# A change to a kernel

A Trainium2 kernel in raw Bass. Each change is traced through the code before it is run; then its result is given, and at the end why.

## The inputs

From the reference program:

~~~python
kernel_name = 'mk_gps_d1_gnn_r8_bf3e38'
~~~

The reference program's inputs, by name, type and shape:

~~~text
x: float32 [1250, 768]
src: int32 [21250]
dst: int32 [21250]
L0_gnn_norm_g: float32 [768]
L0_gnn_norm_b: float32 [768]
L0_gnn_W1: float32 [768, 768]
L0_gnn_a_src1: float32 [4, 192]
L0_gnn_a_dst1: float32 [4, 192]
L0_gnn_b1: float32 [768]
L0_gnn_W2: float32 [768, 192]
L0_gnn_a_src2: float32 [2, 96]
L0_gnn_a_dst2: float32 [2, 96]
L0_gnn_b2: float32 [192]
L0_gnn_Wu: float32 [960, 768]
L0_gnn_bu: float32 [768]
L0_mix_qkv_w: float32 [768, 2304]
L0_mix_qkv_b: float32 [2304]
L0_mix_proj_w: float32 [768, 768]
L0_mix_proj_b: float32 [768]
L0_mix_fc1_w: float32 [768, 3072]
L0_mix_fc1_b: float32 [3072]
L0_mix_fc2_w: float32 [3072, 768]
L0_mix_fc2_b: float32 [768]
L0_mix_ln1_w: float32 [768]
L0_mix_ln1_b: float32 [768]
L0_mix_ln2_w: float32 [768]
L0_mix_ln2_b: float32 [768]
L0_ffn_router_w: float32 [4, 768]
L0_ffn_router_b: float32 [4]
L0_ffn_w1: float32 [4, 768, 1536]
L0_ffn_b1: float32 [4, 1536]
L0_ffn_w2: float32 [4, 1536, 768]
L0_ffn_b2: float32 [4, 768]
L0_ffn_ln_g: float32 [768]
L0_ffn_ln_b: float32 [768]
~~~

## The kernel

This version passes the check below. Parts that the changes do not touch are left out, as marked.

~~~python
from contextlib import ExitStack
import concourse.bass as bass
from concourse import mybir
N = 1250
D = 768
TP = 125
NT = N // TP
CH = 418
NCH = 3
NS = CH * NCH
CHUNKS = ((0, 416), (416, 416), (832, 418))
CP = 416
P = 128
# ... lines 14 to 57 left out
NV1 = sum(k for _, k in VROWS)
NV2 = sum(k for _, k in VROWS2)
# ... lines 60 to 85 left out
JOB0 = [NCH * n for n in BEFORE]
# ... lines 87 to 90 left out
STEPS1, STEPS = NT * H1, NT * (H1 + H2)
QJOBS = NCH * KT
# ... lines 93 to 95 left out
def up_order(group):
    if group == 0:
        return [(b, c) for c in range(NCH) for b in range(SIZES[group])]
    if seven(group):
        return [(0, 0), (1, 1), (0, 2), (1, 0), (0, 1), (1, 2)]
    return [(b, c) for b in range(SIZES[group]) for c in range(NCH)]
# ... lines 102 to 112 left out
def chunk_of(t):
    last = (t + 1) * TP - 1
    return max(c for c, (a, n) in enumerate(CHUNKS) if a <= last)
# ... lines 116 to 135 left out
def gps_layer(nc, A, out):
    ctx = ExitStack()
    with ctx:
# ... lines 139 to 164 left out
        follow("pool_first", ("zsel_ok", 1), ("z_zero", 4), ("s_split", 2 * PAIRS[-1]))
# ... lines 166 to 174 left out
        def at(name, value):
            return sem(name), value + kept.get(name, (name, 0))[1]
        def sb(name, shape, dt, stack=ctx):
            return stack.enter_context(nc.sbuf_tensor(name, shape, dt))
# ... lines 179 to 187 left out
        xq_d = dram("xq_d", (2, P, HW, CP), fp32)
# ... lines 189 to 191 left out
        ident = sb("ident", [P, P], fp32)
# ... lines 193 to 201 left out
        S = sb("S", [TP, NT, 8], fp32)
# ... lines 203 to 223 left out
        def area(*groups):
            made, size = {}, 0
            widest = []
            for g in groups:
                n = sum(_bytes(s, d) for _, s, d in g)
# ... lines 229 to 238 left out
        RZ = area([("zsel", [P, KT, P], f32r)], [("spare", [P, D], fp32)])
        zsel = RZ["zsel"]
        def pages(tag, ks):
            return [(f"{tag}_{h}{k}", page, f32r) for k in ks for h in ("hi", "lo")]
        RX = area([("X_hi", [P, KT, N], f32r), ("X_lo", [P, KT, N], f32r)],
# ... lines 244 to 247 left out
                  [(f"md{q}_", [TP, N], fp32) for q in range(2)] + [(f"PT{q}_", [TP, N], fp32) for q in range(2)]
                  + [("G2_", [TP, NT, H2, C2 + 1], fp32), ("ssb2_", [TP, H2, N], fp32), ("rr0_", [TP, N], fp32)],
                  [("X2", [TP, NT - EARLY, D], fp32)] + [(f"cen{q}", [TP, D], fp32) for q in range(2)])
        RT = area([("TOK", [TP, NT, D], fp32)],
# ... lines 252 to 257 left out
        RM = area([("iota", [TP, NS], fp16), ("D1z", [TP, TP], fp16), ("identb", [TP, TP], bf16), ("Zs", [TP, 2 * CH + TP], bf16)]
# ... lines 259 to 263 left out
                  + [(f"S1h{q}_", [TP, NS], bf16) for q in range(RING)] + [(f"D1h{q}_", [TP, TP], bf16) for q in range(RING)]
# ... lines 265 to 272 left out
                  + [(f"T_{k}", [P, HW, CP], f32r) for k in ("hi1", "lo1", "hi2")],
                  [(f"h{k}{b}_", [P, N], f32r) for b in range(2) for k in ("h", "l")] + [("tr0_", [P, CH], fp32)]
                  + [(f"h{k}", [P, N], f32r) for k in ("h2", "l2", "h3")])
        RW = area(pages("wu", range(KT)),
                  [(f"sm{q}", [TP, N], fp32) for q in range(3)] + [("ssb", [TP, H1, N], fp32)],
                  [(f"sm{q}_", [TP, N], fp32) for q in range(3)] + [("out2_0", [TP, H2 * C2], fp32), ("out2_1", [TP, H2 * C2], fp32),
# ... lines 279 to 283 left out
                  + [(f"T_{k}", [P, HW, CP], f32r) for k in ("lo2", "hi3", "lo3")] + [("cp0", [P, CP], fp32)],
# ... lines 285 to 287 left out
                  + [("T_lo2_", [P, HW, CP], f32r), ("qs0", [P, HW, CP], fp32), ("qs1", [P, HW, CP], fp32)],
                  pages("dw___", range(2)) + [("b2r___", [TP, D], fp32), ("tr1___", [P, CH], fp32), ("tr2___", [P, CH], fp32)]
                  + [("xq0", [P, HW, CP], fp32), ("xq1", [P, HW, CP], fp32)])
# ... lines 291 to 305 left out
        X_hi, X_lo, TOK, G, TK = RX["X_hi"], RX["X_lo"], RT["TOK"], RT["G"], RT["TK"]
# ... lines 307 to 316 left out
        cp = [RW["cp0"][:], RZ["spare"][:, 0:CP]]
        ln_g, ln_b = RW["b2r"][:], RZ["spare"][0:TP, :]
        def quarter(r, d):
            return [X_[:, HW * r:HW * r + HW, CHUNKS[d][0]:CHUNKS[d][0] + CP] for X_ in (X_hi, X_lo)]
# ... lines 321 to 323 left out
        X = [(X_hi[:, k, :], X_lo[:, k, :]) for k in range(KT)]
        pa = ctx.enter_context(nc.psum_tensor("pa", [P, 4, 512], fp32))
        pb = ctx.enter_context(nc.psum_tensor("pb", [P, 4, 512], fp32))
# ... lines 327 to 348 left out
        def sums(i):
            return (pa[:, 3, :], pb[:, 0 if i < STEPS1 else 3, :])[i % 2]
        def early_sums(s):
            return pb[0:TP, s, :]
        def apply_banks(r):
            return ((pb[:, 2, :], pb[:, 3, :]), (pa[:, 0, :], pa[:, 3, :]))[r % 2]
        def project_slot(t):
            return (pb[0:TP, 0:2, 0:HD2], pa[0:TP, 1:3, 0:HD2])[t % 2]
        def q_slot(r):
            return (r - QLAST + 2) % QRING
        def down_slot(group, t):
            if group == LASTS[0]:
                return wide(pa, t % 2)
            return wide((pa, pa, pb, pb)[t % 4], t % 2)
# ... lines 363 to 366 left out
        def edge_sums(t):
            return pb if t == 1 else pa
        def graph_slot(u):
            return wide(pa if u >= NT - XFIRST - 1 and (u - NT + XFIRST) % 2 else pb, 0)
        def out2_bank(t):
            return (pb[0:C2, 2, :], pa[0:C2, 0, :])[t == NT - 1]
        def layer_bank(t):
            return (pb[0:TP, 1, :], pa[0:TP, 3, :])[t == NT - 1]
# ... lines 375 to 382 left out
        def _(sp):
# ... lines 384 to 597 left out
        def _(pe):
# ... lines 599 to 609 left out
            def six_transposes(bank4, bank2, src):
                for m in range(KT):
                    last = nc.tensor.transpose(six(bank4, bank2, m), src[:, m * P:(m + 1) * P], ident[0:TP, 0:TP])
# ... lines 613 to 617 left out
            for k in range(2):
                last = nc.tensor.matmul(pb[0:NT, 2, k * P:k * P + NEP], RM["cmm"][:, k, :], ident[0:NEP, 0:NEP], start=True, stop=True)
            last.then_inc(sem("e_bb"), 1)
            pe.wait_ge(*at("s_f", 1))
            for v in range(2):
                for half in range(2):
                    last = nc.tensor.transpose(pb[0:TP, 1, (2 * v + half) * EW:(2 * v + half) * EW + NEP],
                                               RM["ef"][:, v, half * TP:(half + 1) * TP], ident[0:NEP, 0:NEP])
# ... lines 626 to 628 left out
            nc.tensor.transpose(pb[:, 0, 0:NV1], vst[0:NV1, 0:P], ident[0:NV1, 0:NV1])
            nc.tensor.transpose(pb[:, 0, P:P + NV2], vst[0:NV2, P:2 * P], ident[0:NV2, 0:NV2])
            nc.tensor.transpose(pb[0:C2, 0, 2 * P:2 * P + 2], vst[0:2, 2 * P:2 * P + C2], ident[0:2, 0:2]).then_inc(sem("v_tr"), 1)
            pe.wait_ge(*at("e_bc", 1))
            nc.tensor.matmul(pb[0:1, 3, 0:NT], RM["bc"][:, 0:1], ident[0:NT, 0:NT], start=True, stop=True)
            nc.tensor.matmul(pb[0:1, 3, 16:16 + NT], RM["bc"][:, 2:3], ident[0:NT, 0:NT], start=True, stop=True)
# ... lines 635 to 642 left out
            def edge_counts(t):
# ... lines 644 to 648 left out
                for c in range(NCH):
# ... lines 650 to 655 left out
                with pe.Fori(0, turns[t][0]) as p:
                    for q in range(RING):
                        pe.wait_ge(*at(f"oh{q}", p + turns[t][1] + 1 if t else p + 1))
                        for c in range(NCH):
                            last = nc.tensor.matmul(acc[0:TP, c, 0:CH], RM[f"D1h{q}"][:], RM[f"S1h{q}"][:, c * CH:(c + 1) * CH],
                                                    start=False, stop=True, skip_group_check=True)
                        last.then_inc(sem(f"oh_used{q}"), 1)
                nc.tensor.matmul(acc[0:TP, NCH - 1, 0:2], RM["D1z"][:], RM["iota"][:, 0:2], start=False, stop=True,
                                 skip_group_check=True).then_inc(sem("e_acc"), 1)
            def x_transposes(u):
                pe.wait_ge(*at("ln_xn", u + 1))
                if u:
                    pe.wait_ge(*at("x_ev", u))
                else:
                    pe.wait_ge(*at("e_sb", XFIRST))
                six_transposes(pb[:, 3, :], pb[:, 2, :], TOK[:, u, :]).then_inc(sem("x_tr"), 1)
            def graph_product(u, between=lambda k: None):
                pe.wait_ge(*at("x_lo", u + 1))
                if u == NT - XFIRST - 1:
                    pe.wait_ge(*at("e_sb", NT))
                if u:
                    pe.wait_ge(*at("wt_ev", u if u < NT - XFIRST - 1 else u - 1))
                token_tile(graph_slot(u), u, X, wu, [PG_WU + k for k in range(KT)], between).then_inc(sem("wt_mm"), 1)
            def constant_row():
                pe.wait_ge(*at("c0_w", KT))
                for c in range(2):
                    last = nc.tensor.matmul(pa[0:TP, 2 + c, 0:HD2], ones[:, 0:TP], RE["c0w"][:, c * HD2:(c + 1) * HD2], start=True, stop=True)
                last.then_inc(sem("c0_mm"), 1)
            pe.wait_ge(*at("bnd", 1))
            pe.wait_ge(*at("c_const", 4))
            turns_of(0)
            for t in range(NT):
                edge_counts(t)
                for u in x_tiles(t):
                    x_transposes(u)
                    if u:
                        graph_product(u - 1, lambda k: {1: turns_of, 3: turns_before}.get(k, lambda n: None)(t + 1))
                    else:
                        turns_of(t + 1)
                        turns_before(t + 1)
            for u in range(NT - XFIRST, NT):
                x_transposes(u)
                if u == NT - XFIRST:
                    pe.wait_ge(*at("e_sb", NT))
                graph_product(u - 1)
            graph_product(NT - 1)
            def spread_columns(bank, scores, heads):
                for h in range(heads):
                    last = nc.tensor.transpose(bank[:, h * TP:(h + 1) * TP], scores[:, h:h + 1].broadcast_to([TP, TP]), ident[0:TP, 0:TP])
                return last
            def half_tile(n, used=0):
                c, t = unit(n)
                cols, bank = columns(t), pb[0:TP, 2 + n % 2, 0:HD2]
                for k, ((xh_, xl_), (wh_, wl_)) in enumerate(zip(X, w1)):
                    if n == 0:
                        pe.wait_ge(*at("bw_split", PG_W1 + k + 1))
                    for q, (x_, w_) in enumerate(((xh_, wh_), (xh_, wl_), (xl_, wh_))):
                        last = nc.tensor.matmul(bank, x_[:, cols], w_[:, c * HD2:(c + 1) * HD2],
                                                start=(k == 0 and q == 0), stop=(k == KT - 1 and q == 2))
                    if k < used:
                        last.then_inc(sem("x_used"), 1)
                last.then_inc(sem("g_mm"), 1)
            def spread(n):
                pe.wait_ge(*at("g_s", n + 1))
                if n >= 2:
                    pe.wait_ge(*at("ssb_ev", n - 1))
                c, t = unit(n)
                spread_columns(pb[0:TP, n % 2, :], S[:, t, 2 * c:2 * c + 2], 2).then_inc(sem("ssb_mm"), 1)
            pe.wait_ge(*at("x_ev", NT))
            for n in range(2 * NT):
                if n >= 2:
                    pe.wait_ge(*at("g_ev", n - 1))
                half_tile(n, used=2 if n == 2 * NT - 1 else 0)
                if n == 0:
                    constant_row()
                if n == 1:
                    pe.wait_ge(*at("wt_ev", NT))
                    pe.wait_ge(*at("c0_ev", 1))
                if n >= 1:
                    spread(n - 1)
            def weights_back(i):
                pe.wait_ge(*at("at_ex", i + 1))
                for q, (a, b) in enumerate(GROUPS):
                    if i:
                        pe.wait_ge(*at("at_ev" if q else "at_e0", 2 * (i - 1) + q if q else i))
                    for j in range(a, b):
                        last = nc.tensor.transpose(pa[0:TP, q, (j - a) * TP:(j - a + 1) * TP], sm[i % 3][:, columns(j)], ident[0:TP, 0:TP])
                    last.then_inc(sem("at_tr"), 1)
            def weights_back_part(s, part):
                i = STEPS1 + s
                if part:
                    pe.wait_ge(*at("at_ex", i + 1))
                    nc.tensor.transpose(pb[0:TP, 2 + s, 0:TP], sm[i % 3][:, columns(NT - 1)], ident[0:TP, 0:TP]).then_inc(sem(f"tb{s}"), 1)
                    return
                pe.wait_ge(*at(f"xa{s}", 1))
                for q, (a, b) in enumerate(GROUPS):
                    pe.wait_ge(*at("at_ev" if q else "at_e0", 2 * (i - 1) + q if q else i))
                    for j in range(a, min(b, NT - 1)):
                        last = nc.tensor.transpose(pa[0:TP, q, (j - a) * TP:(j - a + 1) * TP], sm[i % 3][:, columns(j)], ident[0:TP, 0:TP])
                    last.then_inc(sem("at_tr"), 1)
            def gather_part(s, part, between=lambda j: None):
                i = STEPS1 + s
                if part:
                    pe.wait_ge(*at(f"ev{s}", 1))
                    j = NT - 1
                    nc.tensor.matmul(early_sums(s)[:, P:P + C2 + 1], RX[f"PT{i % 2}"][:, columns(j)], RX["G2"][:, j, s, :], start=True, stop=True,
                                     skip_group_check=True).then_inc(sem("at_o"), 1)
                    return
                pe.wait_ge(*at("at_e0", i + 1))
                pe.wait_ge(*at("at_ev", 2 * i + 2))
                pe.wait_ge(*at("at_n", STEPS1))
                pe.wait_ge(*at("ssb2_ev", NT - 1))
                for j in range(NT - 1):
                    between(j)
                    nc.tensor.matmul(early_sums(s)[:, 0:C2 + 1], RX[f"PT{i % 2}"][:, columns(j)], RX["G2"][:, j, s, :],
                                     start=(j == 0), stop=(j == NT - 2), skip_group_check=True)
            def gather(i, between=lambda j: None):
                layer, t, h = step_of(i)
                pe.wait_ge(*at("at_e0", i + 1))
                pe.wait_ge(*at("at_ev", 2 * i + 2))
                if i >= 2:
                    pe.wait_ge(*at("at_n", i - 1))
                n = C1 + 1 if layer == 1 else C2 + 1
                for j in range(NT):
                    between(j)
                    rows = G[:, j, h, :] if layer == 1 else RX["G2"][:, j, h, :]
# ... lines 782 to 787 stand in the diff
                    pe.wait_ge(*at("o1_lo", t))
                six_transposes(pb[:, 2, :], pb[:, 3, :], RX[f"out1_{t % 2}"][:]).then_inc(sem("o1_tr"), 1)
            def last_back(part):
                t = NT - 1
                pe.wait_ge(*at("at_n", H1 * (t + 1) - 1 + part))
                if part == 0:
                    pe.wait_ge(*at("o1_lo", t))
                for m in blocks_of(part):
                    last = nc.tensor.transpose(six(pb[:, 2, :], pb[:, 3, :], m), RX[f"out1_{t % 2}"][:, m * P:(m + 1) * P], ident[0:TP, 0:TP])
                last.then_inc(sem("o1_tr"), 1)
            def second_layer(t):
                pe.wait_ge(*at("o1_lo", t + 1))
                pe.wait_ge(*at("bw_split", PG_W2 + 2))
                if t:
                    pe.wait_ge(*at("ssb2_ev", t))
                layer_products(t, range(KT)).then_inc(sem("h2_mm"), 1)
            def layer_products(t, blocks):
                for m in blocks:
                    for x_, n in ((RX["o1h"], 2 * C1), (RX["o1l"], C1)):
                        last = nc.tensor.matmul(layer_bank(t)[:, 0:n], x_[:, m, 0:TP], RE[f"w2c{m // 4}"][:, m % 4, 0:n],
                                                start=(m == 0 and n == 2 * C1), stop=(m == KT - 1), skip_group_check=True)
                return last
            def spread2(t):
                pe.wait_ge(*at("g2_s", t + 1))
                pe.wait_ge(*at("h2_ev", t + 1))
                spread_columns(layer_bank(t), S2[:, t, :], H2).then_inc(sem("ssb2_mm"), 1)
            def out2_back(t):
                pe.wait_ge(*at("at_n", STEPS1 + H2 * (t + 1)))
                if 0 < t < NT - 1:
                    pe.wait_ge(*at("o2_lo", t))
                for g in range(H2):
                    last = nc.tensor.transpose(out2_bank(t)[:, g * P:g * P + TP], RW[f"out2_{t % 2}"][:, g * C2:(g + 1) * C2], ident[0:TP, 0:TP])
                last.then_inc(sem("o2_tr"), 1)
            def out2_wu(t):
                pe.wait_ge(*at("o2_lo", t + 1))
                pe.wait_ge(*at("bw_split", PG_WB + H2))
                if t:
                    pe.wait_ge(*at("xg_ev", t))
                for g in range(H2):
                    xh_, xl_ = RW[f"o2h{t % 2}"], RW[f"o2l{t % 2}"]
                    for n, (x_, w_) in enumerate(((xh_, wbp[g][0]), (xh_, wbp[g][1]), (xl_, wbp[g][0]))):
                        for c in range(2):
                            last = nc.tensor.matmul(pb[0:TP, c, 0:HD2], x_[:, g, 0:TP], w_[:, c * HD2:(c + 1) * HD2],
                                                    start=(g == 0 and n == 0), stop=(g == H2 - 1 and n == 2))
                last.then_inc(sem("wb_mm"), 1)
            pe.wait_ge(*at("g_one", 1))
            weights_back(0)
            spread(2 * NT - 1)
            weights_back(1)
            gather(0)
            pe.wait_ge(*at("ssb_ev", 2 * NT))
            gather(1)
            for i in range(2, STEPS1):
                every(i, 10, H1, spread2)
                weights_back(i)
                if i == STEPS1 - 1:
                    second_layer(NT - 2)
                    gather(i - 1, lambda j: spread2(NT - 2) if j == NT // 2 else None)
                elif i > 2:
                    gather(i - 1)
                every(i, 5, H1, out1_back)
                if i < STEPS1 - 1:
                    every(i, 7, H1, second_layer)
            gather(STEPS1 - 1, lambda j: last_back(0) if j == NT // 2 else None)
            weights_back_part(0, 0)
            last_back(1)
            pe.wait_ge(*at("o1_lo", NT))
            layer_products(NT - 1, blocks_of(0))
            pe.wait_ge(*at("o1_lo", NT + 1))
            layer_products(NT - 1, blocks_of(1)).then_inc(sem("h2_mm"), 1)
            pe.wait_ge(*at("g2_one", 1))
            gather_part(0, 0, lambda j: spread2(NT - 1) if j == NT // 2 else None)
            weights_back_part(1, 0)
            weights_back_part(0, 1)
# ... lines 862 to 871 stand in the diff
                every(i - STEPS1, 4, H2, out2_back)
                every(i - STEPS1, 6, H2, out2_wu)
            def mix_back(t):
                pe.wait_ge(*at("xs_a", t + 1))
                if t:
                    pe.wait_ge(*at("xm_ev", t))
                six_transposes(pa[:, 1, :], pa[:, 2, :], normed(t)[:]).then_inc(sem("xm_tr"), 1)
            def kv_product(n):
                g, t = divmod(n, NT)
                pe.wait_ge(*at("k_ok", n + 1))
                for m in range(3):
                    last = nc.tensor.matmul(pa[:, 3 if g == 0 else 0, m * (P + 2):(m + 1) * (P + 2)], RT[f"kt{n % 2}"][:, m * P:(m + 1) * P],
                                            RT[f"vt{n % 2}"][:, m, :], start=(t == 0 and m == 0), stop=(t == NT - 1), skip_group_check=True)
                last.then_inc(sem("kvp"), 1)
            gather(STEPS - 1)
            mix_back(0)
            out2_back(NT - 2)
            out2_wu(NT - 3)
            out2_back(NT - 1)
            mix_back(1)
            out2_wu(NT - 2)
            for n in range(2 * NT):
                g, t = divmod(n, NT)
                if g == 0:
                    pe.wait_ge(*at("xm_lo", t + 1))
                if n == 1:
                    pe.wait_ge(*at("xg_ev", NT))
                if n >= 2:
                    pe.wait_ge(*at("kv_ev", n - 1))
                token_tile(wide(pb, (n + 1) % 2), t, X, kvw[g], [kv_page(g, k) for k in range(KT)]).then_inc(sem("kv_mm"), 1)
                if n == 0:
                    out2_wu(NT - 1)
                if n:
                    kv_product(n - 1)
                if n + 2 < NT:
                    mix_back(n + 2)
            def q_job(r):
                c, m = divmod(r, KT)
                o, w = CHUNKS[c]
                if r >= 2:
                    pe.wait_ge(*at("q_e", r - 1))
                for kk in range(KT):
                    if r == 0:
                        pe.wait_ge(*at("bw_split", PG_Q + kk + 1))
                    (wh_, wl_), (xh_, xl_) = wq[kk], X[kk]
                    for n, (w_, x_) in enumerate(((wh_, xh_), (wh_, xl_), (wl_, xh_))):
                        last = nc.tensor.matmul(pb[:, r % 2, 0:w], w_[:, m * P:(m + 1) * P], x_[:, o:o + w],
                                                start=(kk == 0 and n == 0), stop=(kk == KT - 1 and n == 2))
                last.then_inc(sem("qg_mm"), 1)
            def q_parts(r):
                w = CHUNKS[r // KT][1]
                return RT[f"q_hi{q_slot(r)}"][:, 0:w], RT[f"q_lo{q_slot(r)}"][:, 0:w]
            def q_sum(r):
                c, m = divmod(r, KT)
                w = CHUNKS[c][1]
                qh, ql = q_parts(r)
                pe.wait_ge(*at("q_lo", r + 1))
                for n, (w_, x_) in enumerate(((RE["kd_hi"], qh), (RE["kd_hi"], ql), (RE["kd_lo"], qh))):
                    last = nc.tensor.matmul(pa[0:NHEAD, 1 + c % 2, 0:w], w_[:, m, :], x_, start=(m == 0 and n == 0), stop=(m == KT - 1 and n == 2))
                last.then_inc(sem("q_den"), 1)
            def q_apply(r):
                c, m = divmod(r, KT)
                w = CHUNKS[c][1]
                qh, ql = q_parts(r)
                num, den = apply_banks(r)
                if r >= 2:
# ... lines 938 to 946 stand in the diff
            pe.wait_ge(*at("kv_ev", 2 * NT))
            q_job(0)
            kv_product(2 * NT - 1)
            for r in range(1, QRING + 1):
                q_job(r)
                if r == 3:
                    pe.wait_ge(*at("mats", 1))
                    q_sum(0)
                if r >= 3:
                    q_sum(r - 2)
            for r in range(QLAST):
                q_apply(r)
                if r + QRING + 1 < QJOBS:
                    q_job(r + QRING + 1)
                if r + QRING - 1 < QJOBS:
                    q_sum(r + QRING - 1)
            def project(t):
                pe.wait_ge(*at("att", KT * (chunk_of(t) + 1)))
                if t == 0:
                    pe.wait_ge(*at("q_e", QJOBS))
                if t == 1:
                    pe.wait_ge(*at("z_ok", NCH))
                if t >= 2:
                    pe.wait_ge(*at("l_x1", t - 1))
                token_tile(project_slot(t), t, X, wp, [PG_PJ + k for k in range(KT)]).then_inc(sem("pj_mm"), 1)
            def tile_back(t):
                pe.wait_ge(*at("l_xh", t + 1))
                if t < 2:
                    pe.wait_ge(*at("att", QJOBS - 1 + t))
                else:
                    pe.wait_ge(*at("l_ev", t - 1))
                six_transposes(*apply_banks(t), RM[f"xl{t % 2}"]).then_inc(sem("l_tr"), 1)
            for t in range(3):
                project(t)
                q_apply(QLAST + 2 * t)
                q_apply(QLAST + 2 * t + 1)
            for t in range(3, NT):
                project(t)
                for u in {3: (0, 1)}.get(t, (t - 2,)):
                    tile_back(u)
            def back_to_features(src, t):
                return six_transposes(pb[:, 2 * (t % 2), :], pb[:, 2 * (t % 2) + 1, :], src)
            def up_job(group, b, c, j):
                o, n = CHUNKS[c]
                wh_, wl_ = uw[slot_of(group, b)]
                pe.wait_ge(*at("bw_split", up_page(group, b) + 1))
                if j >= 4:
                    pe.wait_ge(*at("up_act", j - 3))
                if group in LASTS and c == 1:
                    pe.wait_ge(*at("t_hi", T_HIGHS * (1 + LASTS.index(group))))
                for kk in range(KT):
                    for q, (w_, x_) in enumerate(((wh_, X_hi), (wh_, X_lo), (wl_, X_hi))):
                        last = nc.tensor.matmul(pb[:, (j - JOB0[group]) % 4, 0:n], w_[:, kk, :], x_[:, kk, o:o + n],
                                                start=(kk == 0 and q == 0), stop=(kk == KT - 1 and q == 2))
                last.then_inc(sem("up_mm"), 1)
            def down_job(group, t):
                if down_before(group, t) >= 0:
                    pe.wait_ge(*at("dn_acc", down_before(group, t) + 1))
                if t == 2:
                    pe.wait_ge(*at("up_act", JOB0[group + 1]))
                pe.wait_ge(*at("h_lo", hidden_of(group, chunk_of(t))))
                token_tile(down_slot(group, t), t, [(hb_hi[k], hb_lo[k]) for k in range(SIZES[group])], dw,
                           [down_page(group, k) for k in range(SIZES[group])]).then_inc(sem("dn_mm"), 1)
            def half_product(bank, slot, half, right, fresh):
                wh_, wl_ = uw[slot]
                xh_, xl_ = right
                for kk in range(HW):
                    for q, (w_, x_) in enumerate(((wh_, xh_), (wh_, xl_), (wl_, xh_))):
                        last = nc.tensor.matmul(pb[:, bank, 0:CP], w_[:, HW * half + kk, :], x_[:, kk, :], start=(fresh and kk == 0 and q == 0),
                                                stop=(kk == HW - 1 and q == 2), skip_group_check=True)
                last.then_inc(sem("up_mm"), 1)
            def whole_product(b):
                o, n = CHUNKS[2]
                wh_, wl_ = uw[b]
                for kk in range(KT):
                    for q, (w_, x_) in enumerate(((wh_, X_hi), (wh_, X_lo), (wl_, X_hi))):
                        last = nc.tensor.matmul(pb[:, 3, 0:n], w_[:, kk, :], x_[:, kk, o:o + n],
                                                start=(kk == 0 and q == 0), stop=(kk == KT - 1 and q == 2))
                last.then_inc(sem("up_mm"), 1)
            def seven_products(group):
                i, j, built = PAIRS[group], JOB0[group], T_STEPS * (1 + (group > MLP_GROUPS))
                T = [(T_hi[n], T_lo[n]) for n in range(3)]
                pe.wait_ge(*at("up_act", j))
                pe.wait_ge(*at("s_split", 2 * i + 1))
                half_product(0, 0, 0, quarter(0, 0), True)
                pe.wait_ge(*at("t_st", built - 6))
                pe.wait_ge(*at("bw_split", up_page(group, 1) + 1))
                half_product(1, 3, 1, T[0], True)
                pe.wait_ge(*at("u_cp", 3 * i + 1))
                half_product(0, 2, 0, T[1], False)
                half_product(2, 0, 1, quarter(1, 0), True)
                pe.wait_ge(*at("u_cp", 3 * i + 2))
                pe.wait_ge(*at("t_st", built))
                half_product(0, 3, 0, T[2], False)
                whole_product(0)
                pe.wait_ge(*at("s_split", 2 * i + 2))
                pe.wait_ge(*at("u_cp", 3 * i + 3))
                half_product(0, 1, 1, quarter(0, 1), False)
                pe.wait_ge(*at("c_sum", 3 * i + 2))
                half_product(1, 2, 1, quarter(1, 1), False)
                pe.wait_ge(*at("up_act", j + 3))
                whole_product(1)
            def group_jobs(group, hook=lambda n: None):
                if group not in FIRSTS:
                    pe.wait_ge(*at("dn_acc", NT * (group - 1) + 8))
                if seven(group):
                    seven_products(group)
                    return
                for n, (b, c) in enumerate(up_order(group)):
                    up_job(group, b, c, JOB0[group] + n)
                    hook(n)
            def first_group(n):
                if n == 0:
                    tile_back(NT - 2)
                if n == 1:
                    tile_back(NT - 1)
                    pe.wait_ge(*at("l_ev", NT - 1))
                    pe.wait_ge(*at("l_x", 7))
                if n == 3:
                    pe.wait_ge(*at("l_x", NT))
            pe.wait_ge(*at("l_x1", NT - 1))
            pe.wait_ge(*at("l_x", 4))
            group_jobs(0, first_group)
            for t in range(NT):
                down_job(0, t)
            for g in range(1, MLP_GROUPS):
                group_jobs(g)
                if g < MLP_GROUPS - 1:
                    for t in range(NT):
                        down_job(g, t)
# ... lines 1077 to 1082 stand in the diff
                pe.wait_ge(*at("y_xh", t + 1))
                if t >= 2:
                    pe.wait_ge(*at("y_ev", t - 1))
                last = back_to_features(TK[:, t, :], t)
                if t == NT - 2:
                    last = column_sums(pb[:, 2 * (t % 2) + 1, 2 * TP:], t)
                last.then_inc(sem("y_tr"), 1)
            def router():
                pe.wait_ge(*at("r_pool", 1))
                for m in range(KT):
                    o = VC["ffn_router_w"] + m
                    last = nc.tensor.matmul(pa[0:1, 0, 32:32 + EXP], pooled[:, m:m + 1], V[:, o:o + KT * (EXP - 1) + 1:KT],
                                            start=(m == 0), stop=(m == KT - 1))
                last.then_inc(sem("r_log"), 1)
            def column_sums(bank, t):
                for m in range(KT):
                    last = nc.tensor.matmul(bank[:, m:m + 1], TK[:, t, m * P:(m + 1) * P], ones[0:TP, 0:1], start=True, stop=True)
                return last
            def scaled_sums(bank, t):
                for m in range(KT):
                    nc.tensor.matmul(bank[:, m:m + 1], x2s[t % 3][:, m * P:(m + 1) * P], rs[:, 0, t:t + 1], start=(m == 0), stop=False,
                                     skip_group_check=True)
                return nc.tensor.matmul(bank[:, 0:KT], ones[0:TP, :], nm[:, t:t + 1].broadcast_to([TP, KT]), start=False, stop=True,
                                        skip_group_check=True)
            pe.wait_ge(*at("up_act", JOB0[MLP_GROUPS]))
            for t in range(NT):
                down_job(MLP_GROUPS - 1, t)
                if t >= 1:
                    norm_transposes(t - 1)
            norm_transposes(NT - 1)
            def first_expert_group(n):
                if n == 1:
                    pe.wait_ge(*at("r_gates", 1))
                    nc.tensor.matmul(pa[:, 0, 8:8 + TOPK], ones_row[:], rt[0:1, 20:20 + TOPK], start=True, stop=True
                                     ).then_inc(sem("r_gb"), 1)
                if n < 2:
# ... lines 1119 to 1124 stand in the diff
                else:
                    group_jobs(g)
                for t in range(NT):
                    down_job(g, t)
        @block.gpsimd
        def _(pool):
            ch = Chain(pool, sem("pool_chain"))
            g_ = nc.gpsimd
            zf = RE["c0w"][:].rearrange("p (m a n) -> p m a n", m=KT, a=2)
            for m in (ident, tri, RM["identb"], RM["Zs"]):
                g_.memset(m[:], 0.0)
            g_.memset(kdm[:], 1.0)
            g_.memset(zf, 0.0)
            g_.memset(ones[:], 1.0)
            g_.memset(ones_row[:], 1.0)
            for name, value in (("eps5", 1e-5), ("eps8", 1e-8), ("big", BIG), ("tiny", 1e-30)):
                g_.memset(V[:, VC[name]:VC[name] + 1], value)
            g_.memset(rt[:], -3e38)
            g_.memset(RM["ec"][:, 0:4 * EW].rearrange("p (v n) -> p v n", v=4)[:, :, NEP:EW], -1.0)
            ch.link(g_.memset(bdiag[:], 1.0))
            g_.affine_select(out=ident[:], in_=ident[:], compare_op=ALU.not_equal, fill=1.0, base=0,
                             pattern=[[-1, P]], channel_multiplier=1).then_inc(sem("cst"), 1)
            g_.affine_select(out=tri[:], in_=tri[:], compare_op=ALU.is_ge, fill=1.0, base=0,
                             pattern=[[-1, NT]], channel_multiplier=1).then_inc(sem("cst"), 1)
            ix, bc = RM["ix"], RM["bc"]
            g_.iota(ix[:, 0, :], pattern=[[1, NEP]], base=1, channel_multiplier=0, allow_small_or_imprecise_dtypes=True)
            g_.iota(ix[:, 1, :], pattern=[[-1, NEP]], base=NEP, channel_multiplier=0, allow_small_or_imprecise_dtypes=True)
            g_.iota(bc[:, 6:7], pattern=[[0, 1]], base=0, channel_multiplier=TP, allow_small_or_imprecise_dtypes=True)
            g_.iota(bc[:, 7:8], pattern=[[0, 1]], base=TP, channel_multiplier=TP, allow_small_or_imprecise_dtypes=True
                    ).then_inc(sem("e_ix"), 1)
            g_.iota(RM["iota"][:], pattern=[[1, NS]], base=0, channel_multiplier=0, allow_small_or_imprecise_dtypes=True
                    ).then_inc(sem("c_const"), 1)
            g_.memset(RM["D1z"][:], 0.0).then_inc(sem("c_const"), 1)
            for m in (RM["identb"][:], RM["Zs"][:, CH:CH + TP]):
                g_.affine_select(out=m, in_=m, compare_op=ALU.not_equal, fill=1.0, base=0,
                                 pattern=[[-1, TP]], channel_multiplier=1).then_inc(sem("c_const"), 1)
            blocks = bdiag[:].rearrange("p (a n) -> p a n", n=HD)
            ch.link(g_.affine_select(out=blocks, in_=blocks, compare_op=ALU.is_ge, fill=0.0, base=0,
                                     pattern=[[-HD, 2], [0, HD]], channel_multiplier=1))
            g_.affine_select(out=blocks, in_=blocks, compare_op=ALU.is_ge, fill=0.0, base=HD - 1,
                             pattern=[[HD, 2], [0, HD]], channel_multiplier=-1)
            ch.link(g_.affine_select(out=kdm[:], in_=kdm[:], compare_op=ALU.is_ge, fill=0.0, base=0,
                                     pattern=[[P, KT], [-HD, NHEAD]], channel_multiplier=1))
            ch.link(g_.affine_select(out=kdm[:], in_=kdm[:], compare_op=ALU.is_ge, fill=0.0, base=HD - 1,
                                     pattern=[[-P, KT], [HD, NHEAD]], channel_multiplier=-1))
            ch.link(g_.affine_select(out=zf, in_=zf, compare_op=ALU.not_equal, fill=1.0, base=0,
                                     pattern=[[-2, KT], [-1, 2], [0, HD]], channel_multiplier=1))
            g_.tensor_copy(zsel[:].rearrange("p m (a n) -> p m a n", a=2), zf).then_inc(sem("zsel_ok"), 1)
            def split(i, hi, lo, src):
                pool.wait_ge(*at(f"bw_in{i % NRAW}", page_landed(i)))
                ch.link(g_.tensor_copy(hi, src))
                g_.tensor_tensor(lo, src, hi.bitcast(fp32), ALU.subtract).then_inc(sem("bw_split"), 1)
            def split_page(i, pair):
                split(i, pair[0][:], pair[1][:], raw[i % NRAW][:])
            pool.wait_ge(*at("x_tr", NT))
            pool.wait_ge(*at("xn_out", 32 * NT))
            g_.memset(G[:, :, :, C1:C1 + 1], 1.0).then_inc(sem("g_one"), 1)
            pool.wait_ge(*at("g_mm", 2 * NT))
            g_.memset(RX["G2"][:, :, :, C2:C2 + 1], 1.0).then_inc(sem("g2_one"), 1)
            pool.wait_ge(*at("sn", 2))
            pool.wait_ge(*at("ssb_mm", 2 * NT))
            for k in range(2):
                pool.wait_ge(*at("at_st", 3 + 2 * k))
                i, n = PG_W2 + k, (4, 2)[k]
                w = RE[f"w2c{k}"]
                split(i, w[:, :, 0:C1], w[:, :, C1:2 * C1], raw[i % NRAW][:, 0:n * C1].rearrange("p (k n) -> p k n", n=C1))
# ... lines 1191 to 1208 left out
            for q in range(2):
                for k in ("hi", "lo"):
                    last = g_.memset(RE[f"z_{k}{q}"][:].bitcast(fp32), 0.0)
                    last.then_inc(sem("z_zero"), 1)
# ... lines 1213 to 1294 left out
        def _(act):
# ... lines 1296 to 1315 left out
            def x_out(u):
                act.wait_ge(*at("x_tr", u + 1))
                for n, dst in enumerate((X_hi[:, :, columns(u)], RE["fx"][:])):
# ... lines 1319 to 1333 left out
            for t in range(NT):
# ... lines 1335 to 1350 left out
                A_(t0[:].rearrange("p (c n) -> p c n", c=NCH), edge_sums(t)[0:TP, 0:NCH, 0:CH], ACT.Copy).then_inc(sem("e_sb"), 1)
# ... lines 1352 to 1378 left out
            A_(w2(RE["c0"][:]), pa[0:TP, 2:4, 0:HD2], ACT.Copy).then_inc(sem("c0_ev"), 1)
# ... lines 1380 to 1428 left out
            def back_out(i):
# ... lines 1430 to 1432 left out
                A_(RX[f"PT{i % 2}"][:, 0:4 * TP], pa[0:TP, 0, 0:4 * TP], ACT.Copy).then_inc(sem("at_e0"), 1)
            def divided(i):
# ... lines 1435 to 1440 left out
                dst = (RX if layer == 1 else RW)[f"out{layer}_{t % 2}"][:, h * n:(h + 1) * n]
# ... lines 1442 to 1561 left out
            def x_out(t):
# ... lines 1563 to 1565 left out
                for m in range(KT):
                    last = A_(RT[f"ft{t % 2}"][:, m, :], six(pa[:, 1, :], pa[:, 2, :], m), ACT.Identity,
# ... lines 1568 to 1586 left out
            def q_parts(r):
                m, w = r % KT, CHUNKS[r // KT][1]
# ... lines 1589 to 1593 left out
            def z_out(r):
                w = CHUNKS[r // KT][1]
# ... lines 1596 to 1649 left out
            def job_out(group, n, func, bias, src):
                j = JOB0[group] + n
                b, c = up_order(group)[n]
                w = CHUNKS[c][1]
# ... lines 1654 to 1663 left out
            def up(group, func, bias):
# ... lines 1665 to 1676 left out
                for n, (b, c) in enumerate(up_order(group)):
                    act.wait_ge(*at("up_mm", PROD0[group] + n + 1))
                    job_out(group, n, func, bias, pb[:, n % 4, 0:CHUNKS[c][1]])
# ... lines 1680 to 1684 left out
            def pair_out(group, func, bias):
                i, p = PAIRS[group], PROD0[group]
                def keep(q, n):
                    A_(cp[q], pb[:, 0, 0:CP], ACT.Copy).then_inc(sem("u_cp"), 1)
# ... lines 1689 to 1701 left out
                job_out(group, 2, func, bias, pb[:, 3, 0:CHUNKS[2][1]])
                act.wait_ge(*at("up_mm", p + 7))
                job_out(group, 3, func, bias, pb[:, 0, 0:CP])
# ... lines 1705 to 1707 left out
                job_out(group, 5, func, bias, pb[:, 3, 0:CHUNKS[2][1]])
# ... lines 1709 to 1752 left out
        def _(dve):
# ... lines 1754 to 1827 left out
            def x_low(u):
                dve.wait_ge(*at("x_ev", u + 1))
                v.tensor_tensor(X_lo[:, :, columns(u)], RE["fx"][:], X_hi[:, :, columns(u)].bitcast(fp32), ALU.subtract
# ... lines 1831 to 1962 left out
            def back_out_part(s, part):
# ... lines 1964 to 1971 left out
                v.tensor_copy(dst[:, 4 * TP:8 * TP], pa[0:TP, 1, 0:4 * TP]).then_inc(sem("at_ev"), 1)
                dve.wait_ge(*at("at_tr", 3 * i + 3))
                v.tensor_copy(dst[:, columns(NT - 2)], pa[0:TP, 2, 0:TP]).then_inc(sem("at_ev"), 1)
# ... lines 1975 to 1986 left out
            def back_out(i):
                if i >= 2:
                    dve.wait_ge(*at("at_o", i - 1))
                for q, (a, b) in enumerate(GROUPS):
                    if q:
                        dve.wait_ge(*at("at_tr", 3 * i + q + 1))
                        v.tensor_copy(RX[f"PT{i % 2}"][:, a * TP:b * TP], pa[0:TP, q, 0:(b - a) * TP]).then_inc(sem("at_ev"), 1)
# ... lines 1994 to 2103 left out
            def split_tile(t, ft, ready, done):
                cols = columns(t)
                dve.wait_ge(*at(ready, t + 1))
                ch.link(v.tensor_copy(X_hi[:, :, cols], ft))
                v.tensor_tensor(X_lo[:, :, cols], ft, X_hi[:, :, cols].bitcast(fp32), ALU.subtract).then_inc(sem(done), 1)
# ... lines 2109 to 2119 left out
            for n in range(2 * NT):
# ... lines 2121 to 2133 left out
                if n == NT:
                    dve.wait_ge(*at("kvp", NT))
                    v.tensor_copy(RT["KVf"][:, 0:3, :], pa[:, 3, 0:3 * (P + 2)].rearrange("p (m n) -> p m n", m=3)).then_inc(sem("kvf"), 1)
            dve.wait_ge(*at("kvp", 2 * NT))
            v.tensor_copy(RT["KVf"][:, 3:6, :], pa[:, 0, 0:3 * (P + 2)].rearrange("p (m n) -> p m n", m=3)).then_inc(sem("kvf"), 1)
            def queries(r):
                w = CHUNKS[r // KT][1]
# ... lines 2141 to 2148 left out
            def denominators(c):
                w = CHUNKS[c][1]
                zr, zh, zl = RE["zr"][:, 0:w], RE[f"z_hi{c % 2}"][0:NHEAD, 0:w], RE[f"z_lo{c % 2}"][0:NHEAD, 0:w]
                dve.wait_ge(*at("q_den", KT * (c + 1)))
                dve.wait_ge(*at("z_zero", 4))
                if c >= 2:
                    dve.wait_ge(*at("q_ap", KT * (c - 1)))
                ch.link(v.reciprocal(zr, pa[0:NHEAD, 1 + c % 2, 0:w]))
                ch.link(v.tensor_copy(zh, zr))
                v.tensor_tensor(zl, zr, zh.bitcast(fp32), ALU.subtract).then_inc(sem("z_ok"), 1)
            def attended(r):
                c, m = divmod(r, KT)
                o, w = CHUNKS[c]
# ... lines 2162 to 2164 left out
                ch.link(v.tensor_copy(X_hi[:, m, o:o + w], at_))
                v.tensor_tensor(X_lo[:, m, o:o + w], at_, X_hi[:, m, o:o + w].bitcast(fp32), ALU.subtract).then_inc(sem("att"), 1)
# ... lines 2167 to 2208 left out
            def hidden(group, mish=None, hook=lambda n: None):
                i = PAIRS[group]
                for n, (b, c) in enumerate(up_order(group)):
                    j = JOB0[group] + n
                    o, w = CHUNKS[c]
                    z = tr[j % 3][:, 0:w]
                    if seven(group) and n == 0:
# ... lines 2216 to 2223 left out
                        v.tensor_tensor(tr[j % 3][:, 0:CP], pb[:, 2, 0:CP], cp[0], ALU.add).then_inc(sem("c_sum"), 1)
                        dve.wait_ge(*at("u_cp", 3 * i + 3))
                        v.tensor_tensor(tr[(j + 1) % 3][:, 0:CP], pb[:, 1, 0:CP], cp[0], ALU.add).then_inc(sem("c_sum"), 1)
                    if seven(group) and n == 4:
                        dve.wait_ge(*at("h_lo", j))
                        dve.wait_ge(*at("up_mm", PROD0[group] + 8))
                        v.tensor_tensor(z, pb[:, 1, 0:CP], cp[1], ALU.add).then_inc(sem("c_sum"), 1)
# ... lines 2231 to 2349 left out
            v.scalar_tensor_tensor(out=pooled[:], in0=pa[:, 0, 0:KT], scalar=1.0 / N, in1=pooled[:], op0=ALU.mult, op1=ALU.add
# ... lines 2351 to 2353 left out
            ch.link(v.tensor_tensor(rt[0:1, 0:EXP], pa[0:1, 0, 32:32 + EXP], rb[:], ALU.add))
# ... lines 2355 to 2369 left out
            ch.link(v.tensor_copy(gate[:, 0:TOPK], pa[:, 0, 8:8 + TOPK]))
# ... lines 2371 to 2438 left out
~~~

## The check

Each version is built for the chip and then run in the instruction-level simulator with its race detector on. The run must end, and the outputs must be finite and agree with the reference within bounds. A version can fail by a data race, a semaphore race, a deadlock, NaN or inf, wrong values, a read of memory that it has not written, or a refusal by the build. The simulator fills memory that was never written with NaN and refuses most reads of bytes that still belong to an earlier tile.

## Change 1, to the kernel above

~~~diff
--- before.py
+++ after.py
@@ -782,6 +782,9 @@
                     last = nc.tensor.matmul(sums(i)[0:TP, 0:n], RX[f"PT{i % 2}"][:, columns(j)], rows,
                                             start=(j == 0), stop=(j == NT - 1))
                 last.then_inc(sem("at_o"), 1)
+            def constants(n):
+                for _ in range(n):
+                    nc.tensor.matmul(pa[:, 2, 2 * P:3 * P], ident[:], ident[:], start=True, stop=True, skip_group_check=True)
             def out1_back(t):
                 pe.wait_ge(*at("at_n", H1 * (t + 1)))
                 if t:
@@ -862,10 +865,14 @@
             gather_part(1, 0)
             weights_back_part(1, 1)
             gather_part(0, 1)
+            constants(9)
             gather_part(1, 1)
             for i in range(STEPS1 + 2, STEPS):
                 if i == STEPS1 + 2:
                     pe.wait_ge(*at("ev1", 1))
+                    constants(9)
+                if i == STEPS1 + 4:
+                    constants(7)
                 weights_back(i)
                 if STEPS1 + 2 < i:
                     gather(i - 1)
@@ -938,9 +945,11 @@
                     pe.wait_ge(*at("att", r - 1))
                 for n, (w_, x_) in enumerate(((RE["n_hi"], qh), (RE["n_hi"], ql), (RE["n_lo"], qh))):
                     nc.tensor.matmul(num[:, 0:w], w_[:, m, :], x_, start=(n == 0), stop=(n == 2))
+                if r == 0:
+                    for _ in range(13):
+                        nc.tensor.matmul(den[:, 0:w], zsel[:, m, :], X_hi[:, 0, CHUNKS[NCH - 1][0]:CHUNKS[NCH - 1][0] + w], start=True, stop=True)
+                    pe.wait_ge(*at("z_zero", 4))
                 pe.wait_ge(*at("z_ok", c + 1))
-                if r == 0:
-                    pe.wait_ge(*at("z_zero", 4))
                 for n, z_ in enumerate((RE[f"z_hi{c % 2}"], RE[f"z_lo{c % 2}"])):
                     last = nc.tensor.matmul(den[:, 0:w], zsel[:, m, :], z_[:, 0:w], start=(n == 0), stop=(n == 1))
                 last.then_inc(sem("q_ap"), 1)
@@ -1077,6 +1086,8 @@
             def norm_transposes(t):
                 if t == NT - 1:
                     pe.wait_ge(*at("dn_acc", NT * MLP_GROUPS - 1))
+                    for _ in range(6):
+                        nc.tensor.matmul(pa[:, 1, 0:CP], X_hi[:, 0, 0:P], X_hi[:, 0, 0:CP], start=True, stop=True)
                     pe.wait_ge(*at("y_rs", t + 1))
                     scaled_sums(pa[:, 0, :], t).then_inc(sem("y_sum"), 1)
                     router()
@@ -1119,6 +1130,8 @@
                     pe.wait_ge(*at("y_x", (7, NT)[n]))
             pe.wait_ge(*at("y_ev", NT - 1))
             pe.wait_ge(*at("y_x", 4))
+            for _ in range(13):
+                nc.tensor.matmul(pb[:, 0, 0:CP], X_hi[:, 0, 0:P], X_hi[:, 0, 0:CP], start=True, stop=True)
             for g in range(MLP_GROUPS, ALL_GROUPS):
                 if g == MLP_GROUPS:
                     group_jobs(g, first_expert_group)
~~~

### Trace

1. The diff, hunk by hunk.
- Hunk 1 defines `constants(n)`: n matmuls `ident` × `ident` into `pa[:, 2, 256:384]`, `start=True`, no semaphore.
- Hunk 2 calls it on PE: 9 after `gather_part(0, 1)`, 9 after the `ev1` wait at i = STEPS1+2, 7 at i = STEPS1+4.
- Hunk 3, `q_apply(0)`: 13 matmuls into `den` reading `zsel` and `X_hi[:, 0, 832:832+w]`; the `z_zero` wait moves ahead of the `z_ok` wait.
- Hunk 4, `norm_transposes(NT-1)`: 6 matmuls into `pa[:, 1, 0:416]` reading `X_hi[:, 0, 0:416]`.
- Hunk 5: 13 matmuls into `pb[:, 0, 0:416]` reading the same bytes, before the first expert group.

2. Operands and semaphores. `ident` is fp32 [128,128], written by GpSimd at the start and already read by earlier PE transposes. The other matmuls are f32r × f32r with K = 128, M = 128 and N = 416, within one bank. No increment is added. Both waits in hunk 3 remain ahead of the `z_` matmuls, so the swap changes nothing they see.

3. Hunks 1 and 2: who else uses `pa` bank 2? `at_tr` counts 3 per step, so `GROUPS` has three entries. From `0:4 * TP` and `4 * TP:8 * TP` the groups are (0,4), (4,8), (8,10). Bank 2 holds columns 0:250 and is read by the vector engine: `v.tensor_copy(RX[f"PT{i % 2}"][:, a * TP:b * TP], pa[0:TP, q, 0:(b - a) * TP]).then_inc(sem("at_ev"), 1)`. The dummy columns 256:384 are disjoint from 0:250. The Trainium skill, "PSUM — Partial Sum Buffer", says two engines on one bank and quadrant collide even at disjoint columns. The dummy writes all four quadrants, so each call needs the last bank-2 read ordered before it.

4. Counting `at_ev`. Step i gives two increments (banks 1 and 2), so after step i the count is 2i+2. `back_out_part` part 0 also shows two `at_ev` increments, which keeps the count.

5. First call, after `gather_part(0, 1)`. The last PE writes to bank 2 came from `weights_back_part(1, 0)`, i = STEPS1+1. `gather_part(1, 0)` runs earlier on PE and waits `at_ev` ≥ 2i+2 = 2·STEPS1+4, which includes the copy of `pa[0:TP, 2, 0:TP]` for that step. The next vector read of bank 2 waits `at_tr` 3i+3 of step STEPS1+2, incremented by a transpose issued after the dummies; the same skill page says matmuls complete in program order. Closed on both sides.

6. Second call, i = STEPS1+2. No transpose into `pa` lies between it and step 5's wait, so bank 2 is still drained. Clearing the written-bits of bank 2 hurts no group: `sums` uses `pa` bank 3, `early_sums` uses `pb`, and transposes overwrite.

7. Third call, i = STEPS1+4. With s = STEPS1, the loop runs as follows.
- i = s+2: `weights_back(s+2)`; no gather, since `STEPS1 + 2 < i` is false.
- i = s+3: `weights_back(s+3)` writes bank 2 for q = 2 and brings `at_tr` to 3(s+3)+3. `gather(s+2)` then waits `at_e0` ≥ s+3, `at_ev` ≥ 2(s+2)+2 = 2s+6 and `at_n` ≥ s+1.
- `every(3, 4, H2, out2_back)` and `every(3, 6, H2, out2_wu)` follow. The body of `every` is left out. With lags 4 and 6 in the call and index 3, a firing is doubtful.
- i = s+4: `constants(7)` writes bank 2 before any wait of `weights_back(s+4)`.

8. Is the bank-2 read of step s+3 ordered before those 7 matmuls? That read is `back_out(s+3)`, q = 2, and it brings `at_ev` to 2(s+3)+2 = 2s+8. PE has waited for 2s+6 only. The wait that covers it is in `weights_back(s+4)` at q = 2: `2 * (i - 1) + q` = 2(s+3)+2 = 2s+8, and that comes after the dummies. `at_n` ≥ s+1 belongs to step s, earlier still. Should `out2_back(0)` fire at i = s+3, it waits `at_n` ≥ s+H2. `at_n` for step k needs `gather(k)`, and PE has issued gathers only up to s+2, so that value cannot exceed s+3, which is step s+2. `divided`, which writes the `out` tiles, sits in the scalar block; its increment is left out.

9. The reverse order? `back_out(s+3)` waits `at_o` ≥ s+2 and `at_tr` ≥ 3(s+3)+3. Both come from PE instructions issued before the dummies (`at_o` reaches s+2 with `gather_part(1, 1)`). No printed line holds the copy until the dummies finish. So the vector read of `pa[0:125, 2, 0:250]` and the PE write of `pa[:, 2, 256:384]` are unordered in one bank on shared quadrants: a bank conflict. The bytes do not overlap, so only bank-level tracking reports it.

10. Hunk 3, the write. `apply_banks(0)` gives `num` = `pb` bank 2 and `den` = `pb` bank 3. Their last users were `token_tile(wide(pb, (n + 1) % 2), ...)`, drained by `pe.wait_ge(*at("kv_ev", 2 * NT))`. `q_job` uses `pb` banks 0 and 1. The real `den` group starts with `start=(n == 0)` over the same 416 columns, so the dummy result is overwritten.

11. Hunk 3, the reads. `X_hi[:, 0, 832:1248]` was written by `split_tile`, covered by the `xm_lo` waits up to NT. The next write is `attended(12)` (c = 2, m = 0). Its waits (lines 2162 to 2164) are left out, but its data comes from `q_apply(12)`, issued after these matmuls. `zsel` is now read ahead of `z_zero` ≥ 4. `follow("pool_first", ("zsel_ok", 1), ("z_zero", 4), ...)` suggests that this wait also stood for `zsel_ok`. PE has already waited on `g_one` and `g2_one`, increments of later GpSimd memsets, which cover the earlier `zsel` copy.

12. Hunk 4. `down_slot` for the group in `LASTS[0]` is `wide(pa, t % 2)`; `wide` is left out, and its use at (n+1)%2 suggests bank pairs 0–1 and 2–3. Tile 8 then uses banks 0–1, tile 9 banks 2–3. The wait `dn_acc` ≥ NT·MLP_GROUPS − 1 covers tile 8, so bank 1 is free, and `scaled_sums` takes bank 0 after the same wait. The read of `X_hi[:, 0, 0:416]` spans tiles 0 to 3. If `y_x` counts rewrites of X, `y_ev` ≥ t−1 waits may not cover the second half of those writes; the writer is left out. A read beside unordered `X_hi` writes is possible, not shown.

13. Hunk 5. `back_to_features` puts tile 8 in `pb` banks 0–1; `y_ev` ≥ 9 covers its evacuation. `y_x` ≥ 4 covers tiles 0 to 3, tokens 0:500, which include 0:416. The first `up_job` then restarts bank 0 with `start=True`. This hunk closes.

14. Weighing. Steps 7 to 9 show a PE write and a vector read of `pa` bank 2 with no ordering on any schedule, resting on printed waits: 2s+6 held against 2s+8 needed. It comes first in program order, ahead of the doubtful points in step 12. Values are not corrupted in bytes, so a detector working by address alone would let the version pass. The forecast is a data race, a PSUM bank conflict at `constants(7)`.

Verdict before the run: it fails with a data race (chance of passing: 27 in 100).

### Result

The version failed with a data race.

~~~text
PsumBankConflict: PSUM bank conflict (core 0): DVE READ(pa) and the earlier PE WRITE(pa) both use PSUM bank 2, partitions 0-31, and nothing orders them: the earlier instruction is PE instruction #2564 and engine DVE is only synchronized with PE instructions through #2552.
Prior Instruction I-3888 :  PE Matmult out=[dt.float32@pa_set+1280:[[2048, 128], [1, 128]]] in=[dt.float32@ident_set:[[128, 128], [1, 128]], dt.float32@ident_set:[[128, 128], [1, 128]]] start_tensor_calc=True stop_tensor_calc=True tile_size=(128, 128) tile_position=(0, 0) 
Current Instruction I-19499 : DVE TensorCopy wait:S[pe_back]>=132 out=[dt.float32@PT1_set+1000:[[1250, 125], [1, 250]]] in=[dt.float32@pa_set+1024:[[2048, 125], [1, 250]]]  update:S[at_ev]++1
~~~

## Trying a fix

Steps 7 to 9 found it. `pe_back>=132` matches `at_tr` 3i+3 for i = 43, hence `PT1`, so STEPS1 = 40. The `constants(7)` at i = 44 lacks that copy's `at_ev`: PE holds 86 and needs 88. #2564 lies past DVE's #2552.

~~~diff
--- before.py
+++ after.py
@@ -873,4 +873,5 @@
                     constants(9)
                 if i == STEPS1 + 4:
+                    pe.wait_ge(*at("at_ev", 2 * i))
                     constants(7)
                 weights_back(i)
~~~

At i = 44 the new wait asks for 88, reached when DVE's bank-2 copy of step 43 completes. That copy needs only transposes and gathers PE has already issued, so no deadlock is expected; `weights_back(44)` waits for the same count anyway. The next bank-2 copy follows later PE transposes. What may still surface is the `X_hi` read in `norm_transposes`, where lines are left out. Chance of passing: 77 in 100.

The patched version passed the check.

The run confirms that a wait for 88 ahead of `constants(7)` orders the bank-2 copy of step 43 before the seven dummies; the patched version was not run on a chip. This cures the fault and keeps every dummy matmul. It gives up an overlap: the transposes of step 44 into banks 0 and 1 now also follow that copy. Issuing the seven inside `weights_back`, between its q = 2 wait and its q = 2 transposes, should keep it; this was not run.

## Why change 1 failed

The rule, in the message and in the Trainium skill, "PSUM — Partial Sum Buffer": two engines on one bank and quadrant need ordering even at disjoint columns. In the kernel before the change `weights_back` writes `pa` bank 2 only after its wait `2 * (i - 1) + q`; the seven dummies come ahead of that wait. On a chip, an overlap in time raises `PSUM_COLLISION` and can corrupt the read (not run).

The trace in hindsight. Steps 7 to 9 decided it, and their counts hold. The result settles the doubt in step 14: between two engines the checker tracks PSUM by bank and quadrant, not by address alone. The groups inferred in step 3 hold too. Step 7 left open whether `every` fires; step 12 rested on the left-out `wide`, and steps 12 and 13 on a guessed meaning of `y_x`. The patched version left the `zsel` and `X_hi` reads as they were and passed, so the checker found no race in them.

To carry over. When filler matmuls are added into spare columns of a PSUM bank that another engine evacuates, recount which semaphore value PE has waited for at that exact point against the value the bank's last read produces, and check that the bank's next read waits for a PE matmul or transpose that follows the fillers, or for the fillers themselves. Disjoint columns give no protection within a bank and quadrant.
